# Masked graph attention with feed-forward block and outer residual layer norm

A Trainium2 kernel in Tile, and a series of changes to it. Each change is traced through the code, then its result is given.

`fast_path` walks 1024 items, one per frame, query chunk of 512, half of the heads and block of 128 keys. Each step writes the exponential of the next item (ScalarE), the scores and mask addition of the item after that (TensorE, VectorE) and the value matmuls of the current one. The exponentials of a group's sixteen blocks are summed by accumulating DMAs and GpSimd additions and reduced in `denominator` by matmuls with ones. Projections, denominators, normalisation and the feed-forward part are generators in `fill`, which `advance` resumes between items by due step and credit, with one PSUM bank in `ps_x[1]` for all of them. Tile dependencies and pool slots order the engines, and `general_path` recomputes everything if any softmax sum leaves its safe range.

## The reference

~~~python
import numpy as np
import jax
import jax.numpy as jnp
def _softmax(x, axis=-1):
    return jax.nn.softmax(x, axis=axis)
def _gelu(x):
    return jax.nn.gelu(x, approximate=True)
def _silu(x):
    return jax.nn.silu(x)
def _sigmoid(x):
    return jax.nn.sigmoid(x)
def _layernorm(x, axis=-1, eps=1e-5):
    m = jnp.mean(x, axis=axis, keepdims=True)
    v = jnp.var(x, axis=axis, keepdims=True)
    return (x - m) / jnp.sqrt(v + eps)
def _scatter_add(tgt, idx, src, axis=0):
    return tgt.at[idx].add(src)
def _segment_sum(src, seg, n):
    return jax.ops.segment_sum(src, seg, n)
kernel_name = 'mk_adj_resnorm_d1_adj_256_054488'
def setup_inputs(seed: int = 0):
    np.random.seed(seed)
    _w = jnp.asarray
    def _rec_inputs():
        import jax
        import jax.numpy as jnp
        _gk = jax.random.key(seed)
        x = -7.109e-05 + 0.9999 * jax.random.normal(jax.random.fold_in(_gk, 1), (8, 2048, 256), jnp.float32)
        _a = jax.random.bernoulli(jax.random.fold_in(_gk, 2), 0.00390625, (2048, 2048))
        _a = jnp.logical_or(_a, jnp.swapaxes(_a, -1, -2))
        _a = jnp.logical_or(_a, jnp.eye(2048, dtype=bool))
        adj = _a.astype(jnp.int32)
        return x, adj
    x, adj = _rec_inputs()
    def _L0_gnn_setup():
        import jax, jax.numpy as jnp
        import numpy as np
        EPS = 1e-05
        def _layernorm(x, g, b):
            mu = jnp.mean(x, axis=-1, keepdims=True)
            var = jnp.mean(jnp.square(x - mu), axis=-1, keepdims=True)
            return (x - mu) * jax.lax.rsqrt(var + EPS) * g + b
        key = jax.random.key(seed)
        ks = jax.random.split(key, 8)
        F, N, C, H = (4096, 64, 256, 8)
        x = jax.random.normal(ks[0], (F, N, C), dtype=jnp.float32)
        adj = jax.random.randint(ks[1], (N, N), 0, 2, dtype=jnp.int32)
        adj = jnp.maximum(adj, jnp.eye(N, dtype=jnp.int32))
        s = 1.0 / np.sqrt(C)
        w_qkv = jax.random.normal(ks[2], (C, 3 * C), dtype=jnp.float32) * s
        w1 = jax.random.normal(ks[3], (C, C), dtype=jnp.float32) * s
        b1 = jnp.zeros((C,), dtype=jnp.float32)
        w2 = jax.random.normal(ks[4], (C, C), dtype=jnp.float32) * s
        b2 = jnp.zeros((C,), dtype=jnp.float32)
        ln1_g = jnp.ones((C,), jnp.float32)
        ln1_b = jnp.zeros((C,), jnp.float32)
        ln2_g = jnp.ones((C,), jnp.float32)
        ln2_b = jnp.zeros((C,), jnp.float32)
        return {'x': x, 'adj': adj, 'w_qkv': w_qkv, 'ln1_g': ln1_g, 'ln1_b': ln1_b, 'ln2_g': ln2_g, 'ln2_b': ln2_b, 'w1': w1, 'b1': b1, 'w2': w2, 'b2': b2}
    _L0_gnn_all = _L0_gnn_setup()
    _L0_gnn_in = {k: v for k, v in _L0_gnn_all.items() if k in ('w_qkv', 'ln1_g', 'ln1_b', 'ln2_g', 'ln2_b', 'w1', 'b1', 'w2', 'b2', )}
    del _L0_gnn_all
    return {
        "x": x,
        "adj": adj,
        "L0_gnn_w_qkv": _L0_gnn_in["w_qkv"],
        "L0_gnn_ln1_g": _L0_gnn_in["ln1_g"],
        "L0_gnn_ln1_b": _L0_gnn_in["ln1_b"],
        "L0_gnn_ln2_g": _L0_gnn_in["ln2_g"],
        "L0_gnn_ln2_b": _L0_gnn_in["ln2_b"],
        "L0_gnn_w1": _L0_gnn_in["w1"],
        "L0_gnn_b1": _L0_gnn_in["b1"],
        "L0_gnn_w2": _L0_gnn_in["w2"],
        "L0_gnn_b2": _L0_gnn_in["b2"],
    }
def reference(x, adj, L0_gnn_w_qkv, L0_gnn_ln1_g, L0_gnn_ln1_b, L0_gnn_ln2_g, L0_gnn_ln2_b, L0_gnn_w1, L0_gnn_b1, L0_gnn_w2, L0_gnn_b2):
    import jax
    import jax.numpy as jnp
    def _L0_gnn_ref(x, adj, w_qkv, ln1_g, ln1_b, ln2_g, ln2_b, w1, b1, w2, b2):
        import jax, jax.numpy as jnp
        import numpy as np
        EPS = 1e-05
        def _layernorm(x, g, b):
            mu = jnp.mean(x, axis=-1, keepdims=True)
            var = jnp.mean(jnp.square(x - mu), axis=-1, keepdims=True)
            return (x - mu) * jax.lax.rsqrt(var + EPS) * g + b
        F, N, C = x.shape
        H = 8
        D = C // H
        qkv = jnp.einsum('fnc,ck->fnk', x, w_qkv)
        q, k, v = jnp.split(qkv, 3, axis=-1)
        q = q.reshape(F, N, H, D)
        k = k.reshape(F, N, H, D)
        v = v.reshape(F, N, H, D)
        scores = jnp.einsum('fnhd,fmhd->fhnm', q, k) / jnp.sqrt(jnp.asarray(D, x.dtype))
        mask = (adj > 0)[None, None, :, :]
        scores = jnp.where(mask, scores, jnp.asarray(-1000000000.0, x.dtype))
        attn = jax.nn.softmax(scores, axis=-1)
        t = jnp.einsum('fhnm,fmhd->fnhd', attn, v).reshape(F, N, C)
        x = _layernorm(x + t, ln1_g, ln1_b)
        h = jax.nn.relu(jnp.einsum('fnc,cd->fnd', x, w1) + b1)
        f_out = jnp.einsum('fnd,dc->fnc', h, w2) + b2
        x = _layernorm(x + f_out, ln2_g, ln2_b)
        return x
    x = _layernorm(x + _L0_gnn_ref(x, adj, L0_gnn_w_qkv, L0_gnn_ln1_g, L0_gnn_ln1_b, L0_gnn_ln2_g, L0_gnn_ln2_b, L0_gnn_w1, L0_gnn_b1, L0_gnn_w2, L0_gnn_b2), axis=-1)
    return x
~~~

## The kernel

This version passes the check below.

~~~python
import math
from collections import deque
from contextlib import ExitStack
import concourse.bass as bass
import concourse.tile as tile
from concourse import mybir
from concourse._compat import with_exitstack
from concourse.masks import make_identity
F32 = mybir.dt.float32
BF16 = mybir.dt.bfloat16
I32 = mybir.dt.int32
I8 = mybir.dt.int8
F8 = mybir.dt.float8e5
AF = mybir.ActivationFunctionType
ALU = mybir.AluOpType
AX = mybir.AxisListType
P = 128
H = 8
D = 32
CH = 512
EPS = 1e-5
SUM_MIN = 1e-25
SUM_MAX = 1e19
BANK, MORE, WAIT, TURNED, ROOM, INPUTS = -1, -2, -3, -4, -5, -10
STEP, UNIT, TURN, KEPT = 2200, 1024, 1400, 2200
MASKED = -57344.0
CODE = -5.0
BIG = 2.0 ** 64
LOWEST = -3.0e38
def stats(nc, small, t, mhalf):
    st = small.tile([P, nc.vector.BN_STATS_DIM], F32, name="st")
    nc.vector.bn_stats(st, t)
    mv = small.tile([P, nc.vector.BN_AGGR_DIM], F32, name="mv")
    nc.vector.bn_aggr(mv, st)
    rs = small.tile([P, 1], F32, name="rs")
    nc.gpsimd.tensor_scalar(rs, mv[:, 1:2], EPS, 1.0, op0=ALU.add, op1=ALU.mult)
    nc.gpsimd.tensor_tensor(rs, rs, mhalf, ALU.pow)
    return mv, rs
def in_columns(nc, out, lhsT, rhs, start, stop):
    for r in range(0, P, D):
        nc.tensor.matmul(out[r:r + D], lhsT[:, r:r + D], rhs, start=start, stop=stop)
def normalize(nc, dst, t, mv, rs):
    nc.vector.tensor_scalar(dst, t, mv[:, 0:1], rs, op0=ALU.subtract, op1=ALU.mult)
@with_exitstack
def fast_path(ctx, tc, cst, x, adj, out, RS):
    nc = tc.nc
    F, N, C = x.shape
    NCK, TPC, MB = N // CH, CH // P, N // P
    LD = 3
    dp = ctx.enter_context(tc.tile_pool(name="dp", bufs=1, space=bass.MemoryType.DRAM))
    mkp = ctx.enter_context(tc.tile_pool(name="mkp", bufs=MB // 2 + 1))
    ld = ctx.enter_context(tc.tile_pool(name="ld", bufs=LD))
    kp = ctx.enter_context(tc.tile_pool(name="kp", bufs=3 * NCK))
    qp = ctx.enter_context(tc.tile_pool(name="qp", bufs=6))
    vp = ctx.enter_context(tc.tile_pool(name="vp", bufs=3 * NCK))
    pp = ctx.enter_context(tc.tile_pool(name="pp", bufs=11))
    work = ctx.enter_context(tc.tile_pool(name="work", bufs=1))
    yp = ctx.enter_context(tc.tile_pool(name="yp", bufs=2))
    op = ctx.enter_context(tc.tile_pool(name="op", bufs=1))
    small = ctx.enter_context(tc.tile_pool(name="small", bufs=4))
    ps_s = [ctx.enter_context(tc.tile_pool(name=f"ps_s{i}", bufs=1, space=bass.MemoryType.PSUM)) for i in range(3)]
    ps_x = [ctx.enter_context(tc.tile_pool(name=f"ps_x{i}", bufs=1, space=bass.MemoryType.PSUM)) for i in range(2)]
    ctx.enter_context(tc.manual_schedule())
    ident, identb, wqkv, w1s, w2s = cst["ident"], cst["identb"], cst["wqkv"], cst["w1s"], cst["w2s"]
    state = {"pair": 0, "side": None, "turn": 0, "turned": False, "holder": None, "tails": 0, "credit": 0}
    def columns(out, lhsT, rhs, start, stop):
        state["credit"] -= 4 * out.shape[-1]
        in_columns(nc, out, lhsT, rhs, start, stop)
    def transposes(ps, src, ident=ident):
        state["credit"] -= TURN
        for j, s in enumerate(src):
            nc.tensor.transpose(ps[:, j * P:(j + 1) * P], s, ident)
    def score_pair():
        i = state["pair"]
        state["pair"] = (i + 1) % 3
        return ps_s[i].tile([P, 2, CH], F32, name=f"s{i}")
    def bank(dt=F32):
        shape = [P, CH] if dt == F32 else [P, 2, CH]
        if state["side"] is not None:
            i = 1 - state["side"]
            return ps_x[i].tile(shape, dt, name=f"x{i}")
        i = state["turn"]
        state["turn"] = (i + 1) % 5
        pool = ps_s[i] if i < 3 else ps_x[i - 3]
        return pool.tile(shape, dt, name=f"s{i}" if i < 3 else f"x{i - 3}")
    live = [None] * LD
    def take(shape, dt):
        live.pop(0)
        live.append(ld.tile(shape, dt, name="in"))
        return live[-1]
    def give(t):
        live[:] = [None if u is t else u for u in live]
    MD = dp.tile([NCK, MB // 2, P, 2 * CH // 4], I32, name="md")
    MK = {}
    def words(mask):
        return mask.rearrange("p b q -> p (b q)").bitcast(I32)
    def mask_piece(t, qc, k):
        MK[t, qc, k] = mkp.tile([P, 2, CH], F8, name="mask")
        return MK[t, qc, k]
    def mask_blocks(qc, mc, cv, to=None):
        for half in range(2):
            yield BANK
            ps = bank(BF16)
            for r in range(2):
                for j in range(TPC):
                    rr = 2 * half + r
                    nc.tensor.transpose(ps[:, r, j * P:(j + 1) * P], cv[:, j, rr * P:(rr + 1) * P], identb)
            k = 2 * mc + half
            m = to[half] if to else mask_piece(0, qc, k)
            if half:
                nc.vector.tensor_tensor(m, ps, cst["ones"][:, 0:1, None].to_broadcast([P, 2, CH]), ALU.min, saturate=False)
            else:
                nc.scalar.copy(m.bitcast(I8), ps)
            nc.sync.dma_start(MD[qc, k], words(m))
    def load_mask(f, qc, k):
        nc.sync.dma_start(words(mask_piece(f, qc, k)), MD[qc, k])
    QT, KT, V, XT = {}, {}, {}, {}
    XD = [dp.tile([NCK, P, 2, CH], F32, name=f"xd{f}") for f in range(F)]
    def queries(f, c, xT):
        for g in range(2):
            yield from channels(QT, qp, "qT", (f, c, g), xT, g * P)
    def turn_rows(xc, xT):
        for a in range(2):
            yield BANK
            ps = bank()
            transposes(ps, [xc[:, j, a * P:(a + 1) * P] for j in range(TPC)])
            nc.scalar.copy(xT[:, a, :], ps)
    def turn(f, c):
        yield INPUTS - 2
        xc, xT = take([P, TPC, C], F32), take([P, 2, CH], F32)
        nc.sync.dma_start(xc, x[f, c * CH:(c + 1) * CH, :].rearrange("(j p) c -> p j c", p=P))
        yield 5
        yield from turn_rows(xc, xT)
        give(xc)
        yield 1
        nc.sync.dma_start(XD[f][c], xT)
        XT[f, c] = xT
        give(xT)
    def channels(store, pool, name, key, xT, k0):
        yield BANK
        ps = bank()
        for a in range(2):
            if a:
                yield MORE
            columns(ps, wqkv[:, a, k0:k0 + P], xT[:, a, :], start=(a == 0), stop=(a == 1))
        store[key] = pool.tile([P, CH], F32, name=name)
        nc.scalar.copy(store[key], ps)
    def reload(f, c):
        while (f, c) not in XT:
            yield 1
        yield INPUTS - 1
        xT = take([P, 2, CH], F32)
        nc.sync.dma_start(xT, XD[f][c])
        yield 5
        return xT
    def project(f, c, g, xT=None):
        if xT is None:
            xT = yield from reload(f, c)
            while len(KT) < (2 * f + g) * NCK + c:
                yield 1
        yield from channels(KT, kp, "kT", (f, c, g), xT, C + g * P)
        yield BANK
        ps = bank()
        for j in range(TPC):
            if j:
                yield MORE
            for a in range(2):
                columns(ps[:, j * P:(j + 1) * P], xT[:, a, j * P:(j + 1) * P],
                        wqkv[:, a, 2 * C + g * P:2 * C + (g + 1) * P], start=(a == 0), stop=(a == 1))
        v = vp.tile([P, TPC, P], F32, name="v")
        nc.scalar.copy(v, ps.rearrange("p (j c) -> p j c", c=P))
        V[f, c, g] = v
        give(xT)
    PT, O, OT, RC = {}, {}, {}, {}
    def scores(item):
        f, qc, g, mb = item
        pt = PT[item] = pp.tile([P, 4, CH], F32, name="p")
        ps2 = [score_pair() for _ in range(2)]
        for half in (1, 0):
            for j in range(2):
                r = D * (2 * half + j)
                nc.tensor.matmul(ps2[half][:, j, :], KT[f, mb // TPC, g][r:r + D, (mb % TPC) * P:(mb % TPC + 1) * P],
                                 QT[f, qc, g][r:r + D, :], start=True, stop=True)
        for half, ps in enumerate(ps2):
            nc.vector.tensor_tensor(pt[:, 2 * half:2 * half + 2, :], ps,
                                    MK[f, qc, mb // 2][:, mb % 2, None, :].to_broadcast([P, 2, CH]), ALU.add)
    def exponentials(item):
        nc.scalar.activation(PT[item], PT[item], AF.Exp, scale=1.0 / math.sqrt(D))
    LAST = MB - 1
    def values(item):
        f, qc, g, mb = item
        grp = (f, qc, g)
        if mb == 0:
            i = state["side"]
            O[grp] = ps_x[i].tile([P, CH], F32, name=f"x{i}")
        for h in range(4):
            r = D * h
            nc.tensor.matmul(O[grp][r:r + D, :], V[f, mb // TPC, g][:, mb % TPC, r:r + D], PT[item][:, h, :],
                             start=(mb == 0), stop=(mb == LAST))
        if mb == LAST:
            OT[grp] = op.tile([P, CH], F32, name=f"oT{g}")
            nc.scalar.copy(OT[grp], O.pop(grp))
    POOLED = (0, 3, 6, 8, 11, 13, 15)
    MOVED = ((2, 5, 9, 12), (1, 4, 7, 10, 14))
    ENDED = (13, 15)
    SUM = 4
    def add_up(item):
        f, qc, g, mb = item
        for chain in MOVED:
            if mb in chain[1:]:
                nc.gpsimd.dma_start(PT[f, qc, g, chain[0]], PT.pop(item), accum_op=ALU.add)
        if mb in POOLED[1:] and not ((f, qc, g) == items[-1][:3] and mb in ENDED):
            first = PT[f, qc, g, POOLED[0]]
            nc.gpsimd.tensor_tensor(first, first, PT.pop(item), ALU.add)
    def norm(t):
        mv = small.tile([P, TPC, nc.vector.BN_AGGR_DIM], F32, name="mv")
        for j in range(TPC):
            st = small.tile([P, nc.vector.BN_STATS_DIM], F32, name="st")
            nc.vector.bn_stats(st, t[:, j, :])
            nc.vector.bn_aggr(mv[:, j, :], st)
            yield 1
        rs = small.tile([P, TPC], F32, name="rs")
        nc.gpsimd.tensor_scalar(rs, mv[:, :, 1], EPS, 1.0, op0=ALU.add, op1=ALU.mult)
        nc.gpsimd.tensor_tensor(rs, rs, cst["mhalf"], ALU.pow)
        nb = small.tile([P, TPC], F32, name="nb")
        nc.gpsimd.tensor_tensor(nb, mv[:, :, 0], rs, ALU.mult)
        nc.gpsimd.tensor_scalar(nb, nb, -1.0, 1.0, op0=ALU.mult, op1=ALU.mult)
        yield 2
        for j in range(TPC):
            nc.scalar.activation(t[:, j, :], t[:, j, :], AF.Identity, bias=nb[:, j:j + 1], scale=rs[:, j:j + 1])
            yield 1
    def rows(v):
        return v[:, None, :].to_broadcast([P, TPC, C])
    def denominator(f, qc, g, ready):
        grp = (f, qc, g)
        terms = [PT.pop((f, qc, g, chain[0])) for chain in MOVED + (POOLED,)]
        if (f, qc, g) == items[-1][:3]:
            terms[2:2] = [PT.pop((f, qc, g, b)) for b in ENDED]
        yield BANK
        ps = bank()
        for n, term in enumerate(terms):
            if n:
                yield MORE
            while n == len(terms) - 1 and state["now"] < ready:
                yield WAIT
            state["credit"] -= 4 * CH
            for h in range(4):
                r = D * h
                nc.tensor.matmul(ps[r:r + D, :], cst["ones"], term[:, h, :], start=(n == 0), stop=(n == len(terms) - 1))
        dT = op.tile([P, CH], F32, name="dT")
        nc.scalar.copy(dT, ps)
        yield 1
        yield BANK
        ps = bank()
        transposes(ps, [dT[:, j::TPC] for j in range(TPC)])
        if g == 0:
            RC[f, qc] = op.tile([P, TPC, H], F32, name="rc")
        rc = RC[f, qc]
        den = ps.rearrange("p (j c) -> p j c", c=P)[:, :, ::D]
        nc.vector.reciprocal(rc[:, :, 4 * g:4 * g + 4], den)
        nc.vector.tensor_tensor(RS[:, 0], RS[:, 0], den, ALU.add)
        nc.vector.tensor_tensor(RS[:, 1], RS[:, 1], den, ALU.min)
        if g == 1:
            begin = items.index((f, qc, g, LAST)) + SUM + 2
            start(begin, outcome(f, qc) if (f, qc) != (F - 1, NCK - 1) else finish(f, qc), begin)
    def outcome(f, qc):
        yield ROOM
        state["tails"] += 1
        xin = x[f, qc * CH:(qc + 1) * CH, :].rearrange("(p j) c -> p j c", p=P)
        y = yp.tile([P, TPC, C], F32, name="y")
        yield from divide(f, qc, y)
        nc.gpsimd.dma_start(y, xin, accum_op=ALU.add)
        begin = items.index((f, qc, 1, LAST)) + SUM + 2
        start(begin + 10, tail(f, qc, y, xin), begin + 26)
    def divide(f, qc, y):
        rc = RC.pop((f, qc))
        for gg in range(2):
            oT = OT.pop((f, qc, gg))
            yield BANK
            ps = bank()
            transposes(ps, [oT[:, j::TPC] for j in range(TPC)])
            nc.vector.tensor_tensor(y[:, :, gg * P:(gg + 1) * P].rearrange("p j (h d) -> p j h d", d=D),
                                    ps.rearrange("p (j h d) -> p j h d", h=4, d=D),
                                    rc[:, :, 4 * gg:4 * gg + 4, None].to_broadcast([P, TPC, 4, D]), ALU.mult)
    def tail(f, qc, y, xin):
        yield from norm(y)
        yield from feed_forward(y)
        yield 1
        z = y
        yield from norm(z)
        nc.gpsimd.tensor_tensor(z, z, rows(cst["g2r"]), ALU.mult)
        yield 1
        nc.gpsimd.tensor_tensor(z, z, rows(cst["be2r"]), ALU.add)
        yield 1
        nc.gpsimd.dma_start(z, xin, accum_op=ALU.add)
        yield 7
        yield from norm(z)
        nc.sync.dma_start(out[f, qc * CH:(qc + 1) * CH, :].rearrange("(p j) c -> p j c", p=P), z)
        state["tails"] -= 1
    def norm_halves(t):
        both = []
        for h in range(0, TPC, 2):
            mv = small.tile([P, 2, nc.vector.BN_AGGR_DIM], F32, name="mv")
            for j in range(2):
                st = small.tile([P, nc.vector.BN_STATS_DIM], F32, name="st")
                nc.vector.bn_stats(st, t[:, h + j, :])
                nc.vector.bn_aggr(mv[:, j, :], st)
            rs = small.tile([P, 2], F32, name="rs")
            nc.gpsimd.tensor_scalar(rs, mv[:, :, 1], EPS, 1.0, op0=ALU.add, op1=ALU.mult)
            nc.gpsimd.tensor_tensor(rs, rs, cst["mhalf"][:, 0:2], ALU.pow)
            nb = small.tile([P, 2], F32, name="nb")
            nc.vector.scalar_tensor_tensor(nb, mv[:, :, 0], -1.0, rs, op0=ALU.mult, op1=ALU.mult)
            both.append((h, rs, nb))
        for h, rs, nb in both:
            for j in range(2):
                nc.scalar.activation(t[:, h + j, :], t[:, h + j, :], AF.Identity, bias=nb[:, j:j + 1], scale=rs[:, j:j + 1])
    def finish(f, qc):
        y = yp.tile([P, TPC, C], F32, name="y")
        xr, xb = state["rows"], take([P, TPC, C], F32)
        yield from divide(f, qc, y)
        nc.vector.tensor_tensor(y, y, xr, ALU.add)
        norm_halves(y)
        nc.vector.tensor_tensor(xb, xr, rows(cst["be2r"]), ALU.add)
        yield from feed_forward(y)
        z = y
        norm_halves(z)
        for h in range(0, TPC, 2):
            nc.vector.tensor_tensor(z[:, h:h + 2], z[:, h:h + 2], rows(cst["g2r"])[:, h:h + 2], ALU.mult)
            nc.vector.tensor_tensor(z[:, h:h + 2], z[:, h:h + 2], xb[:, h:h + 2], ALU.add)
        norm_halves(z)
        dst = out[f, qc * CH:(qc + 1) * CH, :].rearrange("(p j) c -> p j c", p=P)
        for h in range(0, TPC, 2):
            nc.sync.dma_start(dst[:, h:h + 2], z[:, h:h + 2])
    def feed_forward(y):
        yield TURNED
        state["turned"] = True
        yT = work.tile([P, 2, CH], F32, name="turned")
        for a in range(2):
            yield BANK
            ps = bank()
            transposes(ps, [y[:, j, a * P:(a + 1) * P] for j in range(TPC)])
            nc.scalar.activation(yT[:, a, :], ps, AF.Identity, bias=cst["be1c"][:, a:a + 1], scale=cst["g1c"][:, a:a + 1])
        yield 1
        nc.gpsimd.tensor_tensor(y, y, rows(cst["g1r"]), ALU.mult)
        yield 1
        nc.gpsimd.tensor_tensor(y, y, rows(cst["be1b2r"]), ALU.add)
        hT = work.tile([P, 2, CH], F32, name="hT")
        for d in range(2):
            yield BANK
            ps = bank()
            for a in range(2):
                if a:
                    yield MORE
                columns(ps, w1s[:, a, d * P:(d + 1) * P], yT[:, a, :], start=(a == 0), stop=(a == 1))
            nc.scalar.activation(hT[:, d, :], ps, AF.Relu, bias=cst["b1s"][:, d:d + 1], scale=1.0)
        state["turned"] = False
        yield 1
        z = y
        for jj in range(0, TPC, 2):
            yield BANK
            ps = bank()
            for j in range(jj, jj + 2):
                if j > jj:
                    yield MORE
                for d in range(2):
                    columns(ps[:, (j - jj) * C:(j - jj + 1) * C], hT[:, d, j * P:(j + 1) * P], w2s[:, d, :],
                            start=(d == 0), stop=(d == 1))
            nc.vector.tensor_tensor(z[:, jj:jj + 2, :], ps.rearrange("p (b c) -> p b c", c=C), z[:, jj:jj + 2, :], ALU.add)
    fill = []
    def start(t, gen, due):
        fill.append([t, gen, 1, due])
        fill.sort(key=lambda e: e[3])
    def resume(e, t):
        e[2] = next(e[1], None)
        state["holder"] = e if e[2] in (MORE, WAIT) else None if state["holder"] is e else state["holder"]
        if e[2] is None:
            fill.remove(e)
        elif e[2] > 0:
            e[0] = t + e[2]
    def advance(t, finish=False):
        state["credit"] = min(max(state["credit"], 0) + STEP, KEPT)
        state["now"] = t
        free = not state["holder"]
        def more():
            if state["holder"] and state["holder"][2] == WAIT:
                return False
            due = [e[3] for e in fill if e[2] == BANK and e[0] <= t or e is state["holder"]]
            return finish or state["credit"] >= UNIT or min(due) <= t
        if state["holder"]:
            resume(state["holder"], t)
            while state["holder"] and more():
                resume(state["holder"], t)
        inputs = True
        for e in list(fill):
            while e[2] is not None and e[0] <= t and e is not state["holder"]:
                if e[2] == BANK:
                    if not free or not more():
                        break
                    free = False
                elif e[2] < INPUTS:
                    inputs = inputs and not any(u is not None for u in live[:INPUTS - e[2]])
                    if not inputs:
                        break
                elif e[2] == TURNED and state["turned"] or e[2] == ROOM and state["tails"] == 2:
                    break
                resume(e, t)
            while e is state["holder"] and more():
                resume(e, t)
    items = [(f, qc, g, mb) for f in range(F) for qc in range(NCK) for g in range(2) for mb in range(MB)]
    LEAD = 2
    FRAME = 2 * NCK * MB
    def ask(f, c):
        xT = yield from reload(f, c)
        yield from queries(f, c, xT)
        give(xT)
    NEXT = {1: [(turn, 0)], 2: [(ask, 1)], 20: [(turn, 1)], 34: [(ask, 2)], 40: [(project, 0, 0)], 50: [(turn, 2)],
            60: [(project, 1, 0)], 66: [(ask, 0), (ask, 3)], 72: [(turn, 3)], 80: [(project, 2, 0)], 92: [(project, 3, 0)],
            100: [(project, 0, 1)], 104: [(project, 1, 1)], 108: [(project, 2, 1)], 112: [(project, 3, 1)]}
    def begin():
        todo = deque((qc, c) for qc in range(NCK) for c in range(NCK))
        rows, cols = [], deque()
        def fetch():
            if todo:
                qc, c = todo.popleft()
                t = pp.tile([P, 4, CH], F32, name="p").bitcast(I32)
                nc.sync.dma_start(t, adj[qc * CH:(qc + 1) * CH, c * CH:(c + 1) * CH].rearrange("(j p) m -> p j m", p=P))
                cols.append((qc, c, t))
        for c in range(NCK):
            rows.append(pp.tile([P, 4, CH], F32, name="p"))
            xc = rows[c][:, 0:2, :].rearrange("p a (b c) -> p (a b) c", c=C)
            nc.sync.dma_start(xc, x[0, c * CH:(c + 1) * CH, :].rearrange("(j p) c -> p j c", p=P))
            fetch()
        fetch()
        while cols:
            qc, c, col = cols.popleft()
            if c % 2 == 0:
                two = pp.tile([P, 4, CH], F32, name="p").rearrange("p a q -> p (a q)").bitcast(BF16)
            cv = two[:, c % 2 * TPC * CH:(c % 2 + 1) * TPC * CH].rearrange("p (j m) -> p j m", m=CH)
            for half, what in enumerate((CODE, MASKED)):
                part = slice(half * 2 * P, (half + 1) * 2 * P)
                nc.vector.tensor_scalar(cv[:, :, part], col[:, :, part], 0.0, what, op0=ALU.is_le, op1=ALU.mult)
            fetch()
            xT = rows[c][:, 2:4, :]
            if qc == 0:
                yield from turn_rows(rows[c][:, 0:2, :].rearrange("p a (b c) -> p (a b) c", c=C), xT)
                nc.sync.dma_start(XD[0][c], xT)
                XT[0, c] = xT
                if c == 0:
                    yield from queries(0, 0, xT)
                yield from project(0, c, 0, xT)
            elif qc == 1:
                yield from project(0, c, 1, xT)
            if qc and c % 2 == 0:
                out4 = take([P, 4, 2, CH], F8)
                give(out4)
            yield from mask_blocks(qc, c, cv, [out4[:, c % 2 * 2 + i] for i in range(2)] if qc else None)
            if (qc, c) == (1, NCK - 1):
                for k in range(LEAD):
                    scores(items[k])
                exponentials(items[0])
    for _ in begin():
        pass
    state["side"] = 0
    for t, (f, qc, g, mb) in enumerate(items):
        if g == 1 and mb % 2 and (f + 1 < F or qc + 1 < NCK):
            load_mask(f + (qc + 1) // NCK, (qc + 1) % NCK, mb // 2)
        for what, *which in NEXT.get(t % FRAME, []):
            to = f if what is ask and which[0] else f + 1
            if to < F:
                at = (0, 0, 0) if what is turn else (which[0], 0, 0) if what is ask else (0, which[1], which[0] * TPC)
                start(t, what(to, *which), t + 3 * MB if what is turn else items.index((to, *at)) - LEAD - 1)
        if t == len(items) - MB // 2:
            state["rows"] = take([P, TPC, C], F32)
            nc.sync.dma_start(state["rows"], x[f, qc * CH:(qc + 1) * CH, :].rearrange("(p j) c -> p j c", p=P))
        if t:
            advance(t)
        if t + 1 < len(items):
            exponentials(items[t + 1])
        if t + LEAD < len(items):
            nf, _, ng, nmb = items[t + LEAD]
            t0 = t
            while (nf, nmb // TPC, ng) not in V:
                advance(t0, finish=True)
                t0 += 1
            scores(items[t + LEAD])
        values(items[t])
        add_up(items[t])
        if mb == LAST:
            start(t + 3, denominator(f, qc, g, t + SUM), t + SUM + 4)
    t = len(items)
    state["side"] = None
    while fill:
        t += 1
        advance(t, finish=True)
@with_exitstack
def general_path(ctx, tc, cst, x, adj, out):
    nc = tc.nc
    F, N, C = x.shape
    NT, NCK, TPC = N // P, N // CH, CH // P
    keep = ctx.enter_context(tc.tile_pool(name="gkeep", bufs=1))
    wk = ctx.enter_context(tc.tile_pool(name="gwork", bufs=1))
    small = ctx.enter_context(tc.tile_pool(name="gsmall", bufs=2))
    psp = ctx.enter_context(tc.tile_pool(name="gps", bufs=2, space=bass.MemoryType.PSUM))
    ident = cst["ident"]
    wqkv, w1s, w2s = cst["wqkv"], cst["w1s"], cst["w2s"]
    qsel = keep.tile([P, 2], F32, name="qsel")
    for i in range(4):
        for par in range(2):
            nc.gpsimd.memset(qsel[i * D:(i + 1) * D, par:par + 1], 1.0 / math.sqrt(D) / BIG if i % 2 == par else 0.0)
    KT = keep.tile([P, 2, N], F32, name="gk")
    QT = keep.tile([P, 2, N], F32, name="gq")
    V = keep.tile([P, NT, C], F32, name="gv")
    with tc.For_i(0, F, 1) as f:
        for c in range(NCK):
            xc = wk.tile([P, TPC, C], F32, name="gx")
            nc.sync.dma_start(xc, x[bass.ds(f, 1), c * CH:(c + 1) * CH, :].rearrange("o (j p) c -> p (o j) c", p=P))
            xT = wk.tile([P, 2, CH], F32, name="gxT")
            ps = psp.tile([P, 2, CH], F32, name="g")
            for a in range(2):
                for j in range(TPC):
                    nc.tensor.transpose(ps[:, a, j * P:(j + 1) * P], xc[:, j, a * P:(a + 1) * P], ident)
            nc.scalar.copy(xT, ps)
            for dst, k0 in ((KT, C), (QT, 0)):
                ps = psp.tile([P, 2, CH], F32, name="g")
                for g in range(2):
                    for a in range(2):
                        nc.tensor.matmul(ps[:, g, :], wqkv[:, a, k0 + g * P:k0 + (g + 1) * P], xT[:, a, :],
                                         start=(a == 0), stop=(a == 1))
                nc.scalar.copy(dst[:, :, c * CH:(c + 1) * CH], ps)
            ps = psp.tile([P, 2, CH], F32, name="g")
            psv = ps.rearrange("p a (b c) -> p (a b) c", c=C)
            for j in range(TPC):
                for a in range(2):
                    nc.tensor.matmul(psv[:, j, :], xT[:, a, j * P:(j + 1) * P], wqkv[:, a, 2 * C:],
                                     start=(a == 0), stop=(a == 1))
            nc.scalar.copy(V[:, c * TPC:(c + 1) * TPC, :], psv)
        with tc.For_i(0, N, P) as n0:
            xs = wk.tile([P, C], F32, name="gxs")
            nc.sync.dma_start(xs, x[bass.ds(f, 1), bass.ds(n0, P), :].rearrange("o p c -> p (o c)"))
            ai = wk.tile([P, N], I32, name="gai")
            nc.sync.dma_start(ai, adj[bass.ds(n0, P), :])
            adjs = wk.tile([P, N], F32, name="gadj")
            nc.vector.tensor_scalar(adjs, ai, 0.0, -1.0, op0=ALU.is_le, op1=ALU.mult)
            q = wk.tile([P, 2, P], F32, name="gqn")
            nc.vector.tensor_copy(q, QT[:, :, bass.ds(n0, P)])
            qz = wk.tile([P, 2, 2, P], F32, name="gqz")
            for par in range(2):
                nc.vector.tensor_scalar(qz[:, :, par, :], q, qsel[:, par:par + 1], None, op0=ALU.mult)
            y = wk.tile([P, C], F32, name="gy")
            for h in range(H):
                g, i = divmod(h, 4)
                j, par = divmod(i, 2)
                sm = wk.tile([P, N], F32, name="gsm")
                mx = small.tile([P, NCK], F32, name="gmx")
                for mc in range(NCK):
                    ps = psp.tile([P, CH], F32, name="g")
                    nc.tensor.matmul(ps, qz[64 * j:64 * j + 64, g, par, :],
                                     KT[64 * j:64 * j + 64, g, mc * CH:(mc + 1) * CH], start=True, stop=True)
                    nc.vector.tensor_tensor_reduce(
                        out=sm[:, mc * CH:(mc + 1) * CH], in0=ps, in1=adjs[:, mc * CH:(mc + 1) * CH], scale=BIG,
                        scalar=LOWEST, op0=ALU.add, op1=ALU.max, accum_out=mx[:, mc:mc + 1])
                nb = small.tile([P, 1], F32, name="gnb")
                nc.vector.tensor_reduce(nb, mx, AX.X, ALU.max, negate=True)
                sums = small.tile([P, 1], F32, name="gsum")
                nc.scalar.activation(sm, sm, AF.Exp, bias=nb, scale=1.0, accum_out=sums)
                rsum = small.tile([P, 1], F32, name="grs")
                nc.vector.reciprocal(rsum, sums)
                o = psp.tile([P, D], F32, name="go")
                for mc in range(NCK):
                    pt = psp.tile([P, TPC, P], F32, name="g")
                    for r in range(TPC):
                        nc.tensor.transpose(pt[:, r, :], sm[:, mc * CH + r * P:mc * CH + (r + 1) * P], ident)
                    pts = wk.tile([P, TPC, P], F32, name="gpt")
                    nc.scalar.copy(pts, pt)
                    for r in range(TPC):
                        m = mc * TPC + r
                        nc.tensor.matmul(o, pts[:, r, :], V[:, m, h * D:(h + 1) * D], start=(m == 0), stop=(m == NT - 1))
                nc.vector.tensor_scalar(y[:, h * D:(h + 1) * D], o, rsum, None, op0=ALU.mult)
            nc.vector.tensor_tensor(y, y, xs, ALU.add)
            mv, rs = stats(nc, small, y, cst["mhalf"][:, 0:1])
            normalize(nc, y, y, mv, rs)
            nc.vector.tensor_tensor(y, y, cst["g1r"], ALU.mult)
            nc.vector.tensor_tensor(y, y, cst["be1r"], ALU.add)
            py = psp.tile([P, 2, P], F32, name="g")
            for a in range(2):
                nc.tensor.transpose(py[:, a, :], y[:, a * P:(a + 1) * P], ident)
            yT = wk.tile([P, 2, P], F32, name="gyT")
            nc.scalar.copy(yT, py)
            ph = psp.tile([P, 2, P], F32, name="g")
            for d in range(2):
                for a in range(2):
                    nc.tensor.matmul(ph[:, d, :], w1s[:, a, d * P:(d + 1) * P], yT[:, a, :], start=(a == 0), stop=(a == 1))
            hT = wk.tile([P, 2, P], F32, name="ghT")
            for d in range(2):
                nc.scalar.activation(hT[:, d, :], ph[:, d, :], AF.Relu, bias=cst["b1s"][:, d:d + 1], scale=1.0)
            pf = psp.tile([P, C], F32, name="g")
            for d in range(2):
                nc.tensor.matmul(pf, hT[:, d, :], w2s[:, d, :], start=(d == 0), stop=(d == 1))
            z = wk.tile([P, C], F32, name="gz")
            nc.vector.tensor_tensor(z, pf, y, ALU.add)
            nc.vector.tensor_tensor(z, z, cst["b2r"], ALU.add)
            mv, rs = stats(nc, small, z, cst["mhalf"][:, 0:1])
            normalize(nc, z, z, mv, rs)
            nc.vector.tensor_tensor(z, z, cst["g2r"], ALU.mult)
            nc.vector.tensor_tensor(z, z, cst["be2r"], ALU.add)
            nc.vector.tensor_tensor(z, z, xs, ALU.add)
            mv, rs = stats(nc, small, z, cst["mhalf"][:, 0:1])
            normalize(nc, z, z, mv, rs)
            nc.sync.dma_start(out[bass.ds(f, 1), bass.ds(n0, P), :].rearrange("o p c -> p (o c)"), z)
@with_exitstack
def kernel_body(
    ctx: ExitStack,
    tc: tile.TileContext,
    x: bass.AP,
    adj: bass.AP,
    w_qkv: bass.AP,
    ln1_g: bass.AP,
    ln1_b: bass.AP,
    ln2_g: bass.AP,
    ln2_b: bass.AP,
    w1: bass.AP,
    b1: bass.AP,
    w2: bass.AP,
    b2: bass.AP,
    out: bass.AP,
):
    nc = tc.nc
    F, N, C = x.shape
    assert C == H * D == 2 * P and N % CH == 0
    NCK, TPC = N // CH, CH // P
    const = ctx.enter_context(tc.tile_pool(name="const", bufs=1))
    cst = {}
    def weight(name, src):
        t = cst[name] = const.tile([P, 2, src.shape[1]], F32, name=name)
        nc.scalar.dma_start(t, src.rearrange("(a p) k -> p a k", p=P))
    def row_of(pool, name, v):
        t = cst[name] = pool.tile([P, C], F32, name=name)
        nc.gpsimd.dma_start(t, bass.AP(tensor=v.tensor, offset=v.offset, ap=[[0, P], [1, C]]))
    def cols_of(name, v):
        t = cst[name] = const.tile([P, 2], F32, name=name)
        nc.gpsimd.dma_start(t, v.rearrange("(a p) -> p a", p=P))
    weight("wqkv", w_qkv)
    weight("w1s", w1)
    weight("w2s", w2)
    cols_of("b1s", b1)
    cols_of("g1c", ln1_g)
    cols_of("be1c", ln1_b)
    for name, v in (("g1r", ln1_g), ("g2r", ln2_g), ("be2r", ln2_b), ("be1b2r", ln1_b)):
        row_of(const, name, v)
    with tc.tile_pool(name="tmp", bufs=1) as tmp:
        row_of(tmp, "b2r", b2)
        nc.gpsimd.tensor_tensor(cst["be1b2r"], cst["be1b2r"], cst.pop("b2r"), ALU.add)
    cst["ident"] = const.tile([P, P], F32, name="ident")
    make_identity(nc, cst["ident"])
    cst["identb"] = const.tile([P, P], BF16, name="identb")
    nc.vector.tensor_copy(cst["identb"], cst["ident"])
    cst["ones"] = const.tile([P, D], F32, name="ones")
    nc.gpsimd.memset(cst["ones"], 1.0)
    cst["mhalf"] = const.tile([P, TPC], F32, name="mhalf")
    nc.gpsimd.memset(cst["mhalf"], -0.5)
    RS = const.tile([P, 2, TPC, H // 2], F32, name="RS")
    nc.gpsimd.memset(RS[:, 0], 0.0)
    nc.gpsimd.memset(RS[:, 1], 1.0)
    fast_path(tc, cst, x, adj, out, RS)
    with tc.tile_pool(name="gd", bufs=1) as gd, \
            tc.tile_pool(name="gdp", bufs=1, space=bass.MemoryType.PSUM) as gdp:
        ok = gd.tile([P, 2], F32, name="ok")
        nc.vector.tensor_reduce(ok[:, 0:1], RS[:, 0].rearrange("p a b -> p (a b)"), AX.X, ALU.add)
        nc.vector.tensor_reduce(ok[:, 1:2], RS[:, 1].rearrange("p a b -> p (a b)"), AX.X, ALU.min)
        nc.vector.tensor_scalar(ok[:, 0:1], ok[:, 0:1], SUM_MAX, None, op0=ALU.is_le)
        nc.vector.tensor_scalar(ok[:, 1:2], ok[:, 1:2], SUM_MIN, None, op0=ALU.is_ge)
        ps = gdp.tile([2, 1], F32, name="okp")
        nc.tensor.matmul(ps, ok, cst["ones"][:, 0:1], start=True, stop=True)
        n_ok = gd.tile([2, 1], F32, name="nok")
        nc.vector.tensor_copy(n_ok, ps)
        ps1 = gdp.tile([1, 1], F32, name="okq")
        nc.tensor.matmul(ps1, n_ok, cst["ones"][0:2, 0:1], start=True, stop=True)
        bad = gd.tile([1, 1], I32, name="bad")
        nc.vector.tensor_scalar(bad, ps1, 2.0 * P, None, op0=ALU.is_lt)
        flag = nc.values_load(bad[0:1, 0:1], min_val=0, max_val=1)
    with tc.If(flag > 0):
        with tc.tile_pool(name="grow", bufs=1) as grow:
            row_of(grow, "be1r", ln1_b)
            row_of(grow, "b2r", b2)
            general_path(tc, cst, x, adj, out)
_PRE = "L0_gnn_"
_INS = ["x", "adj"] + [_PRE + n for n in ("w_qkv", "ln1_g", "ln1_b", "ln2_g", "ln2_b", "w1", "b1", "w2", "b2")]
_OUTS = [((8, 2048, 256), "float32")]
def kernel(**inputs):
    import numpy as _np
    import concourse.bacc as _bacc
    import concourse.tile as _tile
    from concourse import mybir as _mybir
    from concourse.bass_utils import run_bass_kernel_spmd as _run
    nc = _bacc.Bacc("TRN2", target_bir_lowering=False, num_devices=1)
    arrays, args = {}, []
    for name in _INS:
        a = _np.ascontiguousarray(inputs[name])
        arrays[f"in_{name}_dram"] = a
        args.append(nc.dram_tensor(f"in_{name}_dram", a.shape, _mybir.dt.from_np(a.dtype), kind="ExternalInput").ap())
    for i, (shape, dtype) in enumerate(_OUTS):
        dt = _mybir.dt.from_np(_np.dtype(dtype))
        args.append(nc.dram_tensor(f"out_{i}_dram", shape, dt, kind="ExternalOutput").ap())
    with _tile.TileContext(nc) as tc:
        kernel_body(tc, *args)
    r = _run(nc, [arrays], core_ids=[0])
    return r.results[0]["out_0_dram"]
~~~

## The check

Each version is built for the chip and then run in the instruction-level simulator with its race detector on. The run must end, and the outputs must be finite and agree with the reference within bounds. A version can fail by a data race (a PSUM bank conflict among them), a semaphore race, a deadlock, NaN or inf, wrong values, a read of memory that it has not written, or a refusal by the build. The simulator fills memory that was never written with NaN and refuses most reads of bytes that still belong to an earlier tile. Tile gives a tile its slot at its first write; tiles of one tag take their slots in the order in which the code first writes them, while other ready work may be reordered; a deadlock over slots is found when the kernel is built.

## Change 1, to the kernel above

~~~diff
--- before.py
+++ after.py
@@ -201,7 +201,8 @@
             OT[grp] = op.tile([P, CH], F32, name=f"oT{g}")
             nc.scalar.copy(OT[grp], O.pop(grp))
     POOLED = (0, 3, 6, 8, 11, 13, 15)
-    MOVED = ((2, 5, 9, 12), (1, 4, 7, 10, 14))
+    MOVED = ((1, 4, 7, 10), (2, 5, 9, 12))
+    ALONE = 14
     ENDED = (13, 15)
     SUM = 4
     def add_up(item):
@@ -233,9 +234,9 @@
         return v[:, None, :].to_broadcast([P, TPC, C])
     def denominator(f, qc, g, ready):
         grp = (f, qc, g)
-        terms = [PT.pop((f, qc, g, chain[0])) for chain in MOVED + (POOLED,)]
+        terms = [PT.pop((f, qc, g, ALONE))] + [PT.pop((f, qc, g, chain[0])) for chain in MOVED + (POOLED,)]
         if (f, qc, g) == items[-1][:3]:
-            terms[2:2] = [PT.pop((f, qc, g, b)) for b in ENDED]
+            terms[3:3] = [PT.pop((f, qc, g, b)) for b in ENDED]
         yield BANK
         ps = bank()
         for n, term in enumerate(terms):
@@ -486,7 +487,7 @@
         values(items[t])
         add_up(items[t])
         if mb == LAST:
-            start(t + 3, denominator(f, qc, g, t + SUM), t + SUM + 4)
+            start(t + 2, denominator(f, qc, g, t + SUM), t + SUM + 4)
     t = len(items)
     state["side"] = None
     while fill:
~~~

The change takes block 14 out of the `MOVED` chains, passes its tile to `denominator` as a first term of its own, and starts `denominator` one step earlier. Two things are to be checked: whether `pp`'s eleven slots suffice while `ALONE`'s tile waits for its matmul, and whether `terms` holds every block once, fully accumulated when read, including `ENDED` in the last group.

Let T be the step of a group's block 15. When a later `scores` is written, the earlier group still needs four tiles: block 14 and heads 1, 2 and 0. The current group needs up to three heads, and items t, t + 1 and t + 2 three more. That is ten of eleven slots; every other block has its last use in `add_up` of its own step. `denominator` asks for its bank from T + 2, and its due step T + 8 makes `more()` true well before the next group ends at T + 16. The eleventh slot therefore waits only for lines already written.

The blocks number 1 + 4 + 4 + 7 = 16. The last additions into heads 1, 2 and 0 stand at steps T - 5, T - 3 and T, all before T + 2, and each matmul depends on those writes to its tile. Head 0 is the final term, written from T + 4 on.

In the last group `add_up` leaves 13 and 15 alone. `terms[3:3]` gives 14, 1, 2, 13, 15, 0, so each block counts once.

Verdict: it passes the check.

Result: the version passed the check.

## Change 2, on top of change 1

~~~diff
--- before.py
+++ after.py
@@ -50,10 +50,10 @@
     dp = ctx.enter_context(tc.tile_pool(name="dp", bufs=1, space=bass.MemoryType.DRAM))
     mkp = ctx.enter_context(tc.tile_pool(name="mkp", bufs=MB // 2 + 1))
     ld = ctx.enter_context(tc.tile_pool(name="ld", bufs=LD))
-    kp = ctx.enter_context(tc.tile_pool(name="kp", bufs=3 * NCK))
-    qp = ctx.enter_context(tc.tile_pool(name="qp", bufs=6))
-    vp = ctx.enter_context(tc.tile_pool(name="vp", bufs=3 * NCK))
-    pp = ctx.enter_context(tc.tile_pool(name="pp", bufs=11))
+    kp = ctx.enter_context(tc.tile_pool(name="kp", bufs=3 * NCK - 1))
+    qp = ctx.enter_context(tc.tile_pool(name="qp", bufs=4))
+    vp = ctx.enter_context(tc.tile_pool(name="vp", bufs=3 * NCK - 1))
+    pp = ctx.enter_context(tc.tile_pool(name="pp", bufs=12))
     work = ctx.enter_context(tc.tile_pool(name="work", bufs=1))
     yp = ctx.enter_context(tc.tile_pool(name="yp", bufs=2))
     op = ctx.enter_context(tc.tile_pool(name="op", bufs=1))
@@ -415,8 +415,8 @@
         yield from queries(f, c, xT)
         give(xT)
     NEXT = {1: [(turn, 0)], 2: [(ask, 1)], 20: [(turn, 1)], 34: [(ask, 2)], 40: [(project, 0, 0)], 50: [(turn, 2)],
-            60: [(project, 1, 0)], 66: [(ask, 0), (ask, 3)], 72: [(turn, 3)], 80: [(project, 2, 0)], 92: [(project, 3, 0)],
-            100: [(project, 0, 1)], 104: [(project, 1, 1)], 108: [(project, 2, 1)], 112: [(project, 3, 1)]}
+            60: [(project, 1, 0)], 66: [(ask, 3)], 72: [(turn, 3)], 80: [(project, 2, 0)], 98: [(ask, 0)], 100: [(project, 3, 0)],
+            104: [(project, 0, 1)], 108: [(project, 1, 1)], 112: [(project, 2, 1)], 116: [(project, 3, 1)]}
     def begin():
         todo = deque((qc, c) for qc in range(NCK) for c in range(NCK))
         rows, cols = [], deque()
@@ -487,7 +487,7 @@
         values(items[t])
         add_up(items[t])
         if mb == LAST:
-            start(t + 2, denominator(f, qc, g, t + SUM), t + SUM + 4)
+            start(t + 3, denominator(f, qc, g, t + SUM), t + SUM + 4)
     t = len(items)
     state["side"] = None
     while fill:
~~~

The change shrinks `kp`, `vp` and `qp`, gives `pp` a twelfth slot, moves several `ask` and `project` starts later, and starts `denominator` one step later. Two things are to be checked: whether each new `kT`, `v` and `qT` tile is first written after its slot's last reader is issued, and whether `QT`, `KT` and `V` entries exist when `scores` and `values` index them.

`project` stores tiles in a fixed order, because `len(KT)` holds each back for its predecessor. Eleven slots take the current eight and three new ones; the fourth to eighth need one to five current tiles finished. `values` reads those `v` tiles last at frame steps 99, 103, 107, 111 and 115, and `scores` reads their `kT` two steps earlier. The starts are 100, 104, 108, 112 and 116. `ask` starts at 2, 34, 66 and 98, while the chunk before the current one was last read at -3, 29, 61 and 93, so two pairs fill four `qT` slots. `pp` needs ten of twelve. The 8 KiB per partition it gains equals what the other pools give up.

Each `ask` has 27 steps to its due step. For the next frame's chunk 0, banks can be asked from 103, and `scores` indexes `QT` at 126. The earlier-due denominators and `outcome` use twelve bank steps, its own channels four. For `KT` and `V`, the loop `not in V` advances fillers before `scores`, and `project` stores `KT` first.

Verdict: it passes the check.

Result: the version passed the check.

## Change 3, on top of change 2

~~~diff
--- before.py
+++ after.py
@@ -415,8 +415,8 @@
         yield from queries(f, c, xT)
         give(xT)
     NEXT = {1: [(turn, 0)], 2: [(ask, 1)], 20: [(turn, 1)], 34: [(ask, 2)], 40: [(project, 0, 0)], 50: [(turn, 2)],
-            60: [(project, 1, 0)], 66: [(ask, 3)], 72: [(turn, 3)], 80: [(project, 2, 0)], 98: [(ask, 0)], 100: [(project, 3, 0)],
-            104: [(project, 0, 1)], 108: [(project, 1, 1)], 112: [(project, 2, 1)], 116: [(project, 3, 1)]}
+            60: [(project, 1, 0)], 66: [(ask, 0), (ask, 3)], 72: [(turn, 3)], 80: [(project, 2, 0)], 92: [(project, 3, 0)],
+            100: [(project, 0, 1)], 104: [(project, 1, 1)], 108: [(project, 2, 1)], 112: [(project, 3, 1)]}
     def begin():
         todo = deque((qc, c) for qc in range(NCK) for c in range(NCK))
         rows, cols = [], deque()
~~~

The change restores the earlier start steps in `NEXT` for `ask` and `project` while the reduced `kp`, `vp` and `qp` pools stay. Two things are to be checked: whether the next frame's `qT` tiles find a free slot among `qp`'s four when `queries` writes them, and whether the fourth `project` of group 0 writes `kT` and `v` only after their slots' last readers are issued.

In frame 0, `NEXT[66]` starts `ask(0, 3)`, due 93, and `ask(1, 0)`, due 125. `advance` restores the credit to 2200 every step, so a distant due step holds nothing back. The denominator of step 63 and its `outcome` use the bank through step 72. Two steps per channel put the `qT` copies at 74 and 76 for chunk 3, then 78 and 80 for frame 1. (0, 2, 0) is last read at 77, so the copy of 78 gets its slot. At 80 the four slots belong to (0, 2, 1), (0, 3, 0), (0, 3, 1) and (1, 0, 0), and `scores` reads (0, 2, 1) until 93.

The copy waits, so its `ps` keeps the only `ps_x[1]` slot. At step 81 `project(1, 1, 0)` needs that slot for `columns`. Under `manual_schedule` the code's order stands, and the Trainium skill's TensorE page says matmuls start in program order. The score matmuls of items 83 to 95 stand behind it, so (0, 2, 1) never frees. Their seven masks and the two that steps 81 and 83 load for chunk 3 fill the nine slots of `mkp`, so step 85's `load_mask` stops too.

The fourth `project` starts at 92, beyond this circle.

Verdict: it deadlocks.

Result: the version deadlocked.

~~~text
DeadlockException: Deadlock detected!
Tile qT_2746 (needed by I-2747, InstTensorCopy from kernel.py::147) is waiting for a slot of tag 'qT' (without tag= or offset=, a tile's tag is its name) of pool 'qp' (bufs=4); all of that tag's slots are held by qT_1885, qT_2613, qT_2656, qT_2699.
Tile mask_2860 (needed by I-2861, InstDMACopy from kernel.py::116) is waiting for a slot of tag 'mask' (without tag= or offset=, a tile's tag is its name) of pool 'mkp' (bufs=9); all of that tag's slots are held by mask_2060, mask_2106, mask_2155, mask_2201, mask_2247, mask_2289, mask_2330, mask_2766, mask_2813.
Tile x1_2771 (needed by I-2772, InstMatmult from kernel.py::41) is waiting for a slot of tag 'x1' (without tag= or offset=, a tile's tag is its name) of pool 'ps_x1' (bufs=1); all of that tag's slots are held by x1_2720.
[cut]
~~~

## Change 4, to the kernel above

~~~diff
--- before.py
+++ after.py
@@ -414,8 +414,8 @@
         yield from queries(f, c, xT)
         give(xT)
     NEXT = {1: [(turn, 0)], 2: [(ask, 1)], 20: [(turn, 1)], 34: [(ask, 2)], 40: [(project, 0, 0)], 50: [(turn, 2)],
-            60: [(project, 1, 0)], 66: [(ask, 0), (ask, 3)], 72: [(turn, 3)], 80: [(project, 2, 0)], 92: [(project, 3, 0)],
-            100: [(project, 0, 1)], 104: [(project, 1, 1)], 108: [(project, 2, 1)], 112: [(project, 3, 1)]}
+            60: [(project, 1, 0)], 66: [(ask, 3)], 72: [(turn, 3)], 80: [(project, 2, 0)], 98: [(ask, 0)], 100: [(project, 3, 0)],
+            104: [(project, 0, 1)], 108: [(project, 1, 1)], 112: [(project, 2, 1)], 116: [(project, 3, 1)]}
     def begin():
         todo = deque((qc, c) for qc in range(NCK) for c in range(NCK))
         rows, cols = [], deque()
~~~

The change delays the next frame's `ask(0)` from step 66 to 98 and five of its `project` starts from group 0's last onward, leaving the pools unchanged. Two things are to be checked: whether `QT` for the next frame's first chunk exists when `scores` indexes it, and whether the later `reload` calls obtain `ld` buffers in time for `KT` and `V` to be ready in order.

`ask` for the next frame's chunk 0 starts at step 98, and `yield 5` in `reload` lets it ask for a bank from 103. Its due step is 125; `scores` indexes `QT` for head half 0 at 126 and for half 1 at 142. In the 22 steps between, the earlier-due requests come from the denominator of step 111, four bank steps, and one `outcome`, two. Its own two channels take four. Credit is 2200 at every step, so requests are served before they fall due, and both entries exist.

The dues are 125 for `ask` and 137, 141, 145, 149, 153 for the delayed projects. `inputs` lets the earliest due take the oldest of three `ld` buffers, and only once it has been given back. `len(KT)` keeps the same order, so no project holds a buffer that a predecessor still awaits. Each delayed project starts 38 steps before the `scores` that first reads its tile. The loop `not in V` advances fillers if one lags, and `KT` is stored before `V`. Later starts only loosen the slots of `kp` and `vp`.

Verdict: it passes the check.

Result: the version passed the check.

## Change 5, on top of change 2

~~~diff
--- before.py
+++ after.py
@@ -415,7 +415,7 @@
         yield from queries(f, c, xT)
         give(xT)
     NEXT = {1: [(turn, 0)], 2: [(ask, 1)], 20: [(turn, 1)], 34: [(ask, 2)], 40: [(project, 0, 0)], 50: [(turn, 2)],
-            60: [(project, 1, 0)], 66: [(ask, 3)], 72: [(turn, 3)], 80: [(project, 2, 0)], 98: [(ask, 0)], 100: [(project, 3, 0)],
+            60: [(project, 1, 0)], 66: [(ask, 0), (ask, 3)], 72: [(turn, 3)], 80: [(project, 2, 0)], 100: [(project, 3, 0)],
             104: [(project, 0, 1)], 108: [(project, 1, 1)], 112: [(project, 2, 1)], 116: [(project, 3, 1)]}
     def begin():
         todo = deque((qc, c) for qc in range(NCK) for c in range(NCK))
@@ -487,7 +487,7 @@
         values(items[t])
         add_up(items[t])
         if mb == LAST:
-            start(t + 3, denominator(f, qc, g, t + SUM), t + SUM + 4)
+            start(t + 2, denominator(f, qc, g, t + SUM), t + SUM + 4)
     t = len(items)
     state["side"] = None
     while fill:
~~~

The change moves the next frame's `ask(0)` from step 98 back to 66, beside `ask(3)`, and starts `denominator` one step earlier. Two things are to be checked: whether each `pp` slot is released by issued work when `scores` needs it under the earlier `denominator`, and whether a `qp` slot among four is free when `ask(0)` writes its `qT` tiles.

`pp` has twelve slots. A `scores` call meets four tiles of the earlier group (block 14 and heads 1, 2, 0), up to three heads of the current one and three items: ten. All additions into those heads are written by step T, before the denominator's start at T + 2. This place holds.

In frame 0, `ask(0, 3)`, due 93, and `ask(1, 0)`, due 125, both start at 66. The denominator of step 63 and its `outcome` use the bank through 72, and credit 2200 per step lets the rest follow at once. The `qT` copies fall at 74, 76, 78 and 80. (0, 2, 0) is last read at 77 and yields its slot at 78. At 80 the slots belong to (0, 2, 1), (0, 3, 0), (0, 3, 1) and (1, 0, 0).

The waiting copy keeps the only `ps_x[1]` slot. At step 81 the denominator of step 79 needs it for its first `cst["ones"]` matmul. In `manual_schedule` order the score matmuls of items 83 to 95 stand behind that matmul. They are the remaining readers of (0, 2, 1), so its slot never frees; their masks keep `load_mask` stopped as well.

Verdict: it deadlocks.

Result: the version deadlocked.

~~~text
DeadlockException: Deadlock detected!
Tile qT_2746 (needed by I-2747, InstTensorCopy from kernel.py::147) is waiting for a slot of tag 'qT' (without tag= or offset=, a tile's tag is its name) of pool 'qp' (bufs=4); all of that tag's slots are held by qT_1870, qT_2613, qT_2656, qT_2699.
Tile mask_2859 (needed by I-2860, InstDMACopy from kernel.py::116) is waiting for a slot of tag 'mask' (without tag= or offset=, a tile's tag is its name) of pool 'mkp' (bufs=9); all of that tag's slots are held by mask_2064, mask_2112, mask_2155, mask_2201, mask_2247, mask_2289, mask_2330, mask_2766, mask_2811.
Tile x1_2768 (needed by I-2769, InstMatmult from kernel.py::250) is waiting for a slot of tag 'x1' (without tag= or offset=, a tile's tag is its name) of pool 'ps_x1' (bufs=1); all of that tag's slots are held by x1_2720.
[cut]
~~~

## Change 6, on top of change 2

~~~diff
--- before.py
+++ after.py
@@ -201,8 +201,7 @@
             OT[grp] = op.tile([P, CH], F32, name=f"oT{g}")
             nc.scalar.copy(OT[grp], O.pop(grp))
     POOLED = (0, 3, 6, 8, 11, 13, 15)
-    MOVED = ((1, 4, 7, 10), (2, 5, 9, 12))
-    ALONE = 14
+    MOVED = ((2, 5, 9, 12), (1, 4, 7, 10, 14))
     ENDED = (13, 15)
     SUM = 4
     def add_up(item):
@@ -234,9 +233,9 @@
         return v[:, None, :].to_broadcast([P, TPC, C])
     def denominator(f, qc, g, ready):
         grp = (f, qc, g)
-        terms = [PT.pop((f, qc, g, ALONE))] + [PT.pop((f, qc, g, chain[0])) for chain in MOVED + (POOLED,)]
+        terms = [PT.pop((f, qc, g, chain[0])) for chain in MOVED + (POOLED,)]
         if (f, qc, g) == items[-1][:3]:
-            terms[3:3] = [PT.pop((f, qc, g, b)) for b in ENDED]
+            terms[2:2] = [PT.pop((f, qc, g, b)) for b in ENDED]
         yield BANK
         ps = bank()
         for n, term in enumerate(terms):
@@ -415,7 +414,7 @@
         yield from queries(f, c, xT)
         give(xT)
     NEXT = {1: [(turn, 0)], 2: [(ask, 1)], 20: [(turn, 1)], 34: [(ask, 2)], 40: [(project, 0, 0)], 50: [(turn, 2)],
-            60: [(project, 1, 0)], 66: [(ask, 3)], 72: [(turn, 3)], 80: [(project, 2, 0)], 98: [(ask, 0)], 100: [(project, 3, 0)],
+            60: [(project, 1, 0)], 66: [(ask, 0), (ask, 3)], 72: [(turn, 3)], 80: [(project, 2, 0)], 100: [(project, 3, 0)],
             104: [(project, 0, 1)], 108: [(project, 1, 1)], 112: [(project, 2, 1)], 116: [(project, 3, 1)]}
     def begin():
         todo = deque((qc, c) for qc in range(NCK) for c in range(NCK))
~~~

The change returns block 14 to a five-block `MOVED` chain with a three-term `denominator`, and moves the next frame's `ask(0)` from step 98 to 66. Two things are to be checked: whether the `qT` tiles of `ask(0)` are first written after the last readers of their `qp` slots are issued, and whether `terms` includes each block's contribution once within `pp`'s twelve slots.

In frame 0, `ask(0, 3)`, due 93, and `ask(1, 0)`, due 125, start at 66. The three-term denominator of step 63 takes bank steps 66 to 69 and `outcome` 70 and 71. Credit 2200 per step then puts the `qT` copies at 73 and 75, and for frame 1 at 77 and 79. The copy of 77 waits for that step's score matmuls, the last readers of (0, 2, 0), which nothing blocks. At 79 the four slots belong to (0, 2, 1), (0, 3, 0), (0, 3, 1) and (1, 0, 0).

(0, 2, 1) is read until step 93. The waiting copy keeps its `ps` in the only `ps_x[1]` slot, which `columns` of `project(1, 1, 0)` needs at step 80. In `manual_schedule` order the score matmuls of items 82 to 95 follow that matmul on TensorE, so they never issue and the slot never frees. Nine masks stay held, and step 85's `load_mask` stops too.

The sum itself is whole: 7 + 4 + 5 = 16 blocks, with `ENDED` inserted before head 0, and nine of twelve `pp` slots needed.

Verdict: it deadlocks.

Result: the version deadlocked.

~~~text
DeadlockException: Deadlock detected!
Tile qT_2714 (needed by I-2715, InstTensorCopy from kernel.py::147) is waiting for a slot of tag 'qT' (without tag= or offset=, a tile's tag is its name) of pool 'qp' (bufs=4); all of that tag's slots are held by qT_1864, qT_2585, qT_2628, qT_2671.
Tile x1_2740 (needed by I-2741, InstMatmult from kernel.py::41) is waiting for a slot of tag 'x1' (without tag= or offset=, a tile's tag is its name) of pool 'ps_x1' (bufs=1); all of that tag's slots are held by x1_2690.
Tile mask_2855 (needed by I-2856, InstDMACopy from kernel.py::116) is waiting for a slot of tag 'mask' (without tag= or offset=, a tile's tag is its name) of pool 'mkp' (bufs=9); all of that tag's slots are held by mask_2055, mask_2103, mask_2146, mask_2192, mask_2238, mask_2280, mask_2322, mask_2760, mask_2807.
[cut]
~~~
